# A change to a kernel

A Trainium2 kernel in Tile. Each change is traced through the code before it is run; then its result is given, and at the end why.

## The inputs

From the reference program:

~~~python
kernel_name = 'mk_adj_resnorm_d4_adj_64_2a66e1'
~~~

The reference program's inputs, by name, type and shape:

~~~text
x: float32 [8, 2048, 64]
adj: int32 [2048, 2048]
L0_gnn_W: float32 [64, 64]
L0_gnn_a: float32 [128, 1]
L0_gnn_node_weights: float32 [2048]
L0_gnn_node_bias: float32 [2048]
L0_gnn_ln_gamma: float32 [64]
L0_gnn_ln_beta: float32 [64]
L1_gnn_W: float32 [64, 64]
L1_gnn_a: float32 [128, 1]
L2_gnn_W: float32 [64, 64]
L2_gnn_a: float32 [128, 1]
L3_gnn_w0: float32 [1, 1]
L3_gnn_b0: float32 [1]
L3_gnn_wa: float32 [64]
L3_gnn_ba: float32 [64]
~~~

## The kernel

This version passes the check below. Parts that the changes do not touch are left out, as marked.

~~~python
from contextlib import ExitStack
import concourse.bass as bass
import concourse.tile as tile
from concourse import mybir
from concourse.masks import make_identity
from concourse._compat import with_exitstack
F32 = mybir.dt.float32
BF16 = mybir.dt.bfloat16
U8 = mybir.dt.uint8
FP8 = mybir.dt.float8e4
I32 = mybir.dt.int32
AF = mybir.ActivationFunctionType
ALU = mybir.AluOpType
AX = mybir.AxisListType
P = 128
# ... lines 16 to 20 left out
BOTTOM = -86.0
TOP = 65.0
SPAN = 160.0
LSE_UP = 75.0
S_MAX = (40.0, 15.5)
S2_SPAN = 600.0
L3_SPAN = 140.0
HEADROOM = 70.0
X_MAX = 7.9375
MASKED = -1.0e30
L1_MASKED = -1.0e9
@with_exitstack
def gnn4_kernel(ctx: ExitStack, tc: tile.TileContext, t, out):
    nc = tc.nc
    x_in, adjT = t["x"], t["adjT"]
    B, N, F = x_in.shape
    K = N // P
# ... lines 38 to 44 stand in the diff
    small = ctx.enter_context(tc.tile_pool(name="small", bufs=2))
    tmp = ctx.enter_context(tc.tile_pool(name="tmp", bufs=1))
    dram = ctx.enter_context(tc.tile_pool(name="dram", bufs=2, space=bass.MemoryType.DRAM))
    psA = ctx.enter_context(tc.tile_pool(name="psA", bufs=2, space=PSUM))
    pm = ctx.enter_context(tc.tile_pool(name="pm", bufs=2, space=PSUM))
    class InOrder:
        def __init__(self, engine):
            self.engine = engine
        def __getattr__(self, name):
            f = getattr(self.engine, name)
            def call(*args, **kwargs):
                ins = f(*args, **kwargs)
                tc.keep_in_program_order(ins)
                return ins
            return call
    class Slots:
        def __init__(self, n):
            self.n = n
            self.queue = []
        def take(self, n=1):
            me = object()
            self.queue.append(me)
            while self.n < n or self.queue[0] is not me:
                yield 1
            self.queue.pop(0)
            self.n -= n
        def give(self, n=1):
            self.n += n
    pm_slots = Slots(2)
    class Banks:
        shared = False
        pool = None
        stack = None
        @classmethod
        def use(cls, name, bufs):
            if cls.stack is not None:
                cls.stack.close()
            cls.stack = ExitStack()
            cls.pool = cls.stack.enter_context(tc.tile_pool(name=name, bufs=bufs, space=PSUM))
        @classmethod
        def share(cls):
            yield from pm_slots.take()
            cls.shared = True
        @classmethod
        def width(cls):
            return 1 if cls.shared or cls.busy else 2
        busy = 0
    Banks.use("ps0", 4)
    ctx.callback(lambda: Banks.stack.close())
    xT_slots, h_slots, sq_slots, e_slots, v_slots, pl_slots, oT_slots = (
        Slots(1) for _ in range(7)
    )
    vf_slots, nd_slots, o_slots, lo_slots = (Slots(2) for _ in range(4))
    pe, dve, act, pool = (InOrder(e) for e in (nc.tensor, nc.vector, nc.scalar, nc.gpsimd))
    def psum(name):
        return pm.tile([P, 512], F32, tag="pm", name=name)
    def bc_f(v, n=K, f=F):
        return v[:, :, None].to_broadcast([P, n, f])
    def bc_k(v, n=K, f=F):
        return v[:, None, :].to_broadcast([P, n, f])
    ident = consts.tile([P, P], F32, name="ident")
    make_identity(nc, ident)
    ones = consts.tile([P, P], F32, name="ones")
    nc.gpsimd.memset(ones, 1.0)
    mhalf = consts.tile([P, K], F32, name="mhalf")
    nc.gpsimd.memset(mhalf, -0.5)
    class Rows:
        def __init__(self, tile_, unit):
            self.t = tile_
            self.unit = unit
# ... lines 115 to 137 left out
    work = ctx.enter_context(tc.tile_pool(name="work", bufs=2))
    early_ = ExitStack()
    early = early_.enter_context(tc.tile_pool(name="early", bufs=3))
# ... lines 141 to 145 left out
    nodes_r = early.tile([2 * K, P], F32, tag="rt", name="nodes_r", bufs=1)
    nc.scalar.dma_start(nodes_r[:K], t["L0_gnn_node_weights"].rearrange("(k p) -> k p", p=P))
    nc.scalar.dma_start(nodes_r[K:], t["L0_gnn_node_bias"].rearrange("(k p) -> k p", p=P))
    w0 = early.tile([P, F], F32, tag="w0", name="w0", bufs=1)
    for h in range(2):
        nc.scalar.dma_start(w0[h * F : (h + 1) * F], t["L0_gnn_W"])
    a0 = early.tile([P, 2, F], F32, tag="a0", name="a0", bufs=1)
# ... lines 153 to 164 left out
    wm = early.tile([P, 1], F32, tag="wm", name="wm", bufs=1)
    dve.tensor_reduce(wm, w0, AX.X, ALU.add)
    dve.tensor_scalar(wm, wm, 1.0 / F, None, ALU.mult)
    w0s = early.tile([P, F2], F32, tag="w0s", name="w0s", bufs=1)
    dve.tensor_scalar(w0s[:, :F], w0, wm, None, ALU.subtract)
    ga = early.tile([P, 2, F], F32, tag="ga", name="ga", bufs=1)
# ... lines 171 to 180 left out
    edge = consts.tile([P, K, N], FP8, name="edge")
    te = consts.tile([P, K, NB], BF16, name="te")
# ... lines 183 to 193 left out
    def load_raw(jb):
        if jb in AT_W:
            r = work.tile([P, N], I32, tag="w", name=f"raw_{jb}", bufs=4)
            nc.sync.dma_start(r, adjT[jb * P : (jb + 1) * P])
            raws[jb] = [r[:, : N // 2], r[:, N // 2 :]]
        elif jb < K:
            raws[jb] = []
            for h in range(2):
                r = early.tile([P, N // 2], I32, tag="raw", name=f"raw_{jb}_{h}", bufs=4)
                nc.sync.dma_start(
                    r, adjT[jb * P : (jb + 1) * P, h * (N // 2) : (h + 1) * (N // 2)]
                )
                raws[jb].append(r)
    def mask(p, jb):
        for h in range(2):
            dve.tensor_scalar(
                edge[:, jb, h * (N // 2) : (h + 1) * (N // 2)],
# ... lines 211 to 214 left out
        elif jb >= 10:
            load_raw(jb + 2)
        if jb == K2:
# ... lines 218 to 222 left out
        for ib in range(K):
            pe.matmul(
                p[:, 2 * ib : 2 * ib + 2],
                lhsT=edge[:, jb, ib * P : (ib + 1) * P],
# ... lines 227 to 232 left out
    def empties(p):
# ... lines 234 to 244 left out
        q = Banks.pool.tile([P, 512], F32, tag="b", name="p_empty")
# ... lines 246 to 250 left out
    for jb in range(4):
        load_raw(jb)
    load_x(1)
    for jb in range(4, 6):
        load_raw(jb)
    ident2 = consts.tile([P, F], F32, name="ident2")
    lse_up = consts.tile([P, 1], F32, name="lse_up")
    nc.gpsimd.memset(lse_up, LSE_UP)
# ... lines 259 to 267 left out
    s_top = consts.tile([P, 2, B], F32, name="s_top")
# ... lines 269 to 273 left out
    def softplus(f, y, src):
        act.activation(y, src, AF.Abs, scale=l3c[:, 0:1], bias=l3c[:, 1:2])
        act.activation(y, y, AF.Exp, scale=-1.0)
        yield 1
        act.activation(y, y, AF.Ln, bias=1.0)
        act.activation(f, src, AF.Relu, scale=l3c[:, 0:1], bias=l3c[:, 1:2])
# ... lines 280 to 282 left out
    for layer in range(3):
        rs = early.tile([P, F1], F32, tag="rs_w", name=f"rs_{layer}")
        last = early.tile([P, F], F32, tag="last", name=f"last_{layer}")
        rs_w.append(rs)
        last_w.append(last)
# ... lines 288 to 291 left out
        else:
            a_cols.append(
                early.tile([F, 2], F32, tag="a_col", name=f"a_col_{layer}", bufs=2)
# ... lines 295 to 321 left out
    def constants():
        for layer in range(3):
            rs, last = rs_w[layer], last_w[layer]
            rr = early.tile([P, F1], F32, tag="rr", name=f"rr_{layer}", bufs=2)
# ... lines 326 to 341 left out
            RH.append(rh)
            if layer == 0:
                AS.append(None)
                continue
            yield from pm_slots.take()
# ... lines 347 to 349 left out
            rt = early.tile([F, P], F32, tag="rt", name=f"rt_{layer}", bufs=1)
            dve.tensor_copy(rt, p[:F, :P])
            pm_slots.give()
            yield from pm_slots.take()
# ... lines 354 to 361 left out
            pm_slots.give()
            AS.append(as_)
# ... lines 364 to 366 left out
        yield from softplus(fext, small.tile([P, 2], F32, tag="sp", name="sp_ext", bufs=1), ext)
# ... lines 368 to 377 left out
    def inv_std(st, n, name, centered=False):
        s1, s2 = st[:, 0], st[:, 1]
        w = small.tile([P, 2, n], F32, tag="isw", name=f"isw_{name}", bufs=4)
        var, q = w[:, 0], w[:, 1]
        if centered:
            dve.tensor_scalar(var, s2, 1.0 / F, LN_EPS, ALU.mult, ALU.add)
        else:
            dve.scalar_tensor_tensor(q, s1, 1.0 / (F * F), s1, ALU.mult, ALU.mult)
            dve.scalar_tensor_tensor(var, s2, 1.0 / F, q, ALU.mult, ALU.subtract)
            pool.tensor_scalar(var, var, LN_EPS, None, ALU.add)
        pool.tensor_tensor(s2, var, mhalf[:, :n], ALU.pow)
        yield 3 if now[0] < 2 else 2
        if not centered:
            dve.scalar_tensor_tensor(s1, s1, -1.0 / F, s2, ALU.mult, ALU.mult)
    def stats(y, n, name):
        st = small.tile([P, 2, n], F32, tag="st", name=f"st_{name}", bufs=4)
        yield from sq_slots.take()
# ... lines 395 to 397 left out
        yield 2 if now[0] < 2 else 1
        dve.tensor_reduce(st[:, 1], sq, AX.X, ALU.add)
        sq_slots.give()
        yield from inv_std(st, n, name)
        return st[:, 0], st[:, 1]
    def transposed(xT, sums, src, name):
        g0 = 0
        while g0 < 2:
            width = Banks.width()
            ps = []
            yield from pm_slots.take(width)
            for g in range(g0, min(g0 + width, 2)):
# ... lines 410 to 415 left out
                ps.append((g, p))
# ... lines 417 to 424 left out
            pm_slots.give(width)
# ... lines 426 to 431 left out
    def exponentials(sc, s1, s2, s, layer, b, n):
        sc.e = small.tile([P, 3, K], F32, tag="se", name=f"se_{n}", bufs=B + 1)
        for i, v, scale in ((0, s1, 1.0 - ALPHA), (1, s2, ALPHA - 1.0), (2, s2, 1.0)):
            act.activation(sc.e[:, i], v, AF.Exp, scale=scale)
# ... lines 436 to 444 left out
    def mean_pieces(sc, total, n):
        m = small.tile([P, F], F32, tag="mean", name=f"mean_{n}", bufs=3)
        act.activation(m, total, AF.Copy, scale=1.0 / N)
        pm_slots.give()
        a = sc.mean = small.tile([P, F], BF16, tag="mean3", name=f"mean3_{n}", bufs=B + 1)
        for i in range(2):
            act.copy(a, m)
# ... lines 452 to 454 left out
        act.copy(a, m)
        sc.whole = True
    def in_psum(layer, b):
        return layer < 2 and (layer, b) != (0, 0)
    def rows_term(sc, p, n, layer, b):
        if in_psum(layer, b):
            r = small.tile([K, P], F32, tag="rT", name=f"rT_{n}", bufs=1)
            act.copy(r, p)
            r3 = small.tile([K, 3, P], BF16, tag="rT3", name=f"rT3_{n}", bufs=1)
            for i in range(3):
                pool.tensor_copy(r3[:, i], r)
                if i < 2:
                    pool.tensor_tensor(r, r, r3[:, i], ALU.subtract)
            sc.row = dram.tile([3, K, P], BF16, tag="row3_d", name=f"row3_d_{n}", bufs=B + 1)
            nc.sync.dma_start(sc.row.rearrange("m k p -> k m p"), r3)
            return
        rT = small.tile([K, P], F32, tag="rT", name=f"rT_{n}", bufs=1)
        act.copy(rT, p)
        sc.row = dram.tile([K, P], F32, tag="row_d", name=f"row_d_{n}", bufs=B + 1)
# ... lines 474 to 480 stand in the diff
            act.activation(
                xs[:, k],
                x[:, k],
                AF.Identity,
                scale=nodes[:, k : k + 1],
                bias=nodes[:, K + k : K + k + 1],
            )
            if k % step == step - 1:
                yield 1
        yield from xT_slots.take()
        xT = tmp.tile([P, K2, P], F32, tag="xT", name=f"xT_{b}")
        sums = small.tile([P, 2], F32, tag="sums", name=f"sums_{b}", bufs=4)
        yield from transposed(xT, sums, xs, n)
        yield from h_slots.take()
        h = tmp.tile([P, K, F2], F32, tag="h", name=f"h_{b}")
        g0 = 0
        while g0 < 4:
            width = Banks.width()
            ps = []
            yield from pm_slots.take(width)
            for g in range(g0, min(g0 + width, 4)):
# ... lines 502 to 506 left out
                        rhs=w0c.rearrange("p h f -> p (h f)"),
                        start=True,
                        stop=True,
                    )
                ps.append((g, p))
            yield 1
            for g, p in ps:
                act.copy(
                    h[:, 4 * g : 4 * g + 4, :], p[:, : 4 * F2].rearrange("p (k f) -> p k f", f=F2)
                )
            pm_slots.give(width)
            g0 += width
        xT_slots.give()
        yield from sq_slots.take()
        sq = tmp.tile([P, K, F], F32, tag="sq", name=f"sq_h_{b}")
        act.activation(sq, h[:, :, :F], AF.Square)
        yield 2
# ... lines 524 to 530 stand in the diff
        sc = S[0, b] = Scores()
        s = small.tile([P, 2, K], F32, tag="s0", name=f"s_{n}")
        dve.tensor_tensor(
            s, h[:, :, F:].rearrange("p k w -> p w k"), bc_k(rs, 2, K), ALU.mult
        )
        dve.tensor_tensor(s, s, bc_f(s_off, 2, K), ALU.add)
        exponentials(sc, s[:, 0], s[:, 1], s, 0, b, n)()
        yield from pm_slots.take()
        p = psum(f"p_r_{n}")
        pe.transpose(p[:K, :P], sc.e[:, 0], ident)
        yield 1
        rows_term(sc, p[:K, :P], n, 0, b)
        pm_slots.give()
        y = rows_tile(early, "y", f"y_{b}")
        for k in range(K):
            act.activation(y.block(k), h[:, k, :F], AF.Copy, scale=rs[:, k : k + 1])
            if k % step == step - 1 and k < K - 1:
# ... lines 548 to 555 left out
        yield from pm_slots.take()
        p = psum(f"p_mean_{n}")
        pe.matmul(p[:, :F], lhsT=ones, rhs=h[:, 0, :F], start=True, stop=True)
        h_slots.give()
        yield 1
        yield from mean_pieces(sc, p[:, :F], n)
    def scores(layer, b):
        n = f"{layer}_{b}"
        sc = S[layer, b] = Scores()
        yield from xT_slots.take()
        xT = tmp.tile([P, K2, P], F32, tag="xT", name=f"xTv_{n}")
        sums = small.tile([P, 2], F32, tag="sums", name=f"sumsv_{n}", bufs=4)
        yield from transposed(xT, sums, V[layer, b].v, f"{n}v")
        yield from pm_slots.take()
        p = psum(f"p_s_{n}")
        pool.tensor_tensor(sums[:, 0:1], sums[:, 0:1], sums[:, 1:2], ALU.add)
        for q in range(K2):
            pe.matmul(
                p[:, 4 * q : 4 * q + 4], lhsT=xT[:, q], rhs=AS[layer], start=True, stop=True
            )
            if q == K2 // 2 - 1 and now[0] < 2:
                yield 1
        s = p[:, : 4 * K2].rearrange("p (q r w) -> p w q r", r=2, w=2)
        pe.matmul(
            p[:, 64 : 64 + F],
            lhsT=sums[:, 0:1].to_broadcast([P, P]),
            rhs=ident2,
            start=True,
            stop=True,
        )
# ... lines 586 to 595 stand in the diff
            act.copy(s1.rearrange("p w (q r) -> p w q r", r=2), s)
            top = exponentials(sc, s1[:, 0], s1[:, 1], s1, layer, b, n)
            bg.add(mean_pieces(sc, p[:, 64 : 64 + F], n), begun=True)
            yield from pm_slots.take()
            p = psum(f"p_r_{n}")
            pe.transpose(p[:K, :P], sc.e[:, 0], ident)
            yield 1
            top()
            rows_term(sc, p[:K, :P], n, layer, b)
            pm_slots.give()
    def ready(layer, b):
        return (layer, b) in V and hasattr(S.get((layer, b)), "row")
    def prepare(layer, b):
# ... lines 609 to 617 stand in the diff
        (nc.scalar if n == "0_0" else nc.sync).dma_start(
# ... lines 619 to 625 stand in the diff
    def spread(layer, b):
        sc = S[layer, b]
        sc.r = Banks.r
        for c in range(NCH):
            sl = slice(c * 512, (c + 1) * 512)
# ... lines 631 to 650 stand in the diff
        yield from pm_slots.take()
        p = psum(f"p_lim_{nm}")
        pe.matmul(
            p[:, : 2 * NB],
            lhsT=lt.to_broadcast([2 * NB, P]),
            rhs=ident[: 2 * NB, : 2 * NB],
            start=True,
# ... lines 658 to 669 stand in the diff
        dve.tensor_scalar(sc[:, 0], sc[:, 3], SPAN, 1.0 / SPAN, ALU.max, ALU.mult)
        dve.reciprocal(sc[:, 1], sc[:, 0])
        dve.tensor_scalar(sc[:, 2], sc[:, 3], ALPHA, -80.0, ALU.mult, ALU.add)
        dve.tensor_scalar(sc[:, 2], sc[:, 2], 0.0, 40.0, ALU.max, ALU.min)
        dve.scalar_tensor_tensor(
# ... lines 675 to 690 stand in the diff
        )
# ... lines 692 to 698 stand in the diff
        Banks.busy += 1
        p = psum(f"p_lse_{nm}")
        for ib in range(K):
            for jb in range(K):
# ... lines 703 to 714 stand in the diff
            LN2 / (1 << 23),
            -127.0 * LN2,
            ALU.mult,
            ALU.add,
        )
        slots.give()
        Banks.busy -= 1
        dve.tensor_tensor(am, am, bc_k(half_ldeg, NB, K), ALU.subtract)
        dve.tensor_tensor(am, am, bc_f(sc[:, 0], NB, K), ALU.mult)
        dve.tensor_scalar(am, am, -1.0, TOP, ALU.mult, ALU.add)
        dve.scalar_tensor_tensor(
            tt, s[:, 0], 1.0 - ALPHA, bc_f(sc[:, 3], NB, K), ALU.mult, ALU.add
        )
        dve.tensor_tensor(am, am, tt, ALU.min)
        yield 1
        yield from pm_slots.take()
        p = psum(f"p_am_{nm}")
        pe.transpose(p[: NB * K, :P], am.rearrange("p b k -> p (b k)"), ident)
        amT = small.tile([NB * K, P], F32, tag="amT", name=f"amT_{nm}", bufs=1)
        yield 1
        act.copy(amT, p[: NB * K, :P])
        pm_slots.give()
        rows_d = dram.tile([NB * K, P], F32, tag="rows_d", name=f"rows_d_{nm}")
        nc.sync.dma_start(rows_d, amT)
        for i, b in enumerate(bs):
            S[2, b].row = rows_d[i * K : (i + 1) * K, :]
        yield 1
    class Unit:
        pass
    def unit(layer, b):
        u = Unit()
        u.layer, u.b, u.n = layer, b, f"{layer}_{b}"
        u.s = S[layer, b]
        u.acc = [psA.tile([P, 512], F32, tag="acc", name=f"acc_{u.n}_{c}") for c in range(2)]
        return u
# ... lines 750 to 756 stand in the diff
        )
# ... lines 758 to 764 stand in the diff
        )
        ahead[b, jb, c] = e
    def attend(u, jb, last):
        s = u.s
        if u.layer < 2:
            w = work.tile([P, N], F32, tag="w", name=f"w_{u.n}_{jb}", bufs=4)
            parts = 2 if jb in (0, K - 1) and in_psum(u.layer, u.b) else 1
            for c in range(parts):
                sl = slice(c * (N // parts), (c + 1) * (N // parts))
                dve.scalar_tensor_tensor(
                    w[:, sl],
                    s.r[:, sl],
                    s.e[:, 1, jb : jb + 1],
                    edge[:, jb, sl],
                    ALU.max,
                    ALU.mult,
                )
        else:
# ... lines 783 to 785 left out
            for c in range(2):
# ... lines 787 to 791 left out
                elif (u.b + 1, 0) in ahead:
# ... lines 793 to 797 left out
            pe.matmul(
                sums[c],
                lhsT=s.v[:, jb, :],
                rhs=w[:, c * 512 : (c + 1) * 512],
                start=(jb == 0),
                stop=False,
            )
        if jb == K - 1:
            assert s.whole
            for c in range(NCH):
                rows = slice(32 * c, 32 * c + 3)
                pe.matmul(sums[c], lhsT=s.mean[rows], rhs=emptyT[rows], start=False, stop=True)
    def finish(u):
        layer, b = u.layer, u.b
        yield from oT_slots.take()
        oT = tmp.tile([P, 2, 512], F32, tag="oT", name=f"oT_{u.n}")
        for c in range(2):
            act.copy(oT[:, c], u.acc[c])
        if layer == 0:
            hb = early.tile([P, K, F], F32, tag="hb", name=f"hb_{u.n}", bufs=1)
            for sl, y in V[0, b].parts:
                pool.tensor_tensor(
                    hb[:, :, sl], y, bc_k(gamma[:, sl], K, y.shape[2]), ALU.mult
                )
        yield 1
        yield from o_slots.take()
        o = tmp.tile([P, K, F], F32, tag="o", name=f"o_{u.n}", bufs=2)
        o5 = o.rearrange("p (c h s) f -> p c s h f", c=2, h=2)
        done = 0
        while done < 4:
            width = Banks.width()
            ps = []
            yield from pm_slots.take(width)
            for i in range(done, min(done + width, 4)):
                c, s0 = i // 2, 2 * (i % 2)
                p = psum(f"p_o_{u.n}_{c}_{s0}")
                for s in range(2):
                    k = s0 + s
# ... lines 836 to 842 left out
                ps.append((c, s0, p))
            done += width
            if done >= 4:
                oT_slots.give()
# ... lines 847 to 857 left out
                    )
                    continue
                for s in range(2):
                    for h in range(2):
                        act.activation(
                            o5[:, c, s0 + s, h],
                            p4[:, s, h, :F],
                            AF.Copy,
                            scale=den[:, s, h : h + 1],
                        )
            pm_slots.give(width)
        if layer == 2:
            for sl, x in x_cur[b].parts:
                dve.scalar_tensor_tensor(o[:, :, sl], o[:, :, sl], 0.0, x, ALU.max, ALU.add)
            yield 1
        else:
            yield 1
            if layer == 0:
                pool.tensor_tensor(o, o, hb, ALU.add)
                yield 2
            yield from e_slots.take()
            e = tmp.tile([P, K, F], F32, tag="e", name=f"eh_{u.n}")
            act.activation(e, o, AF.Relu, scale=-1.0)
            act.activation(e, e, AF.Exp, scale=-1.0)
            yield 1
            for sl, x in x_cur[b].parts:
                pool.tensor_tensor(
                    e[:, :, sl], e[:, :, sl], x, ALU.add
                )
            act.activation(o, o, AF.Relu)
            yield 1
            pool.tensor_tensor(o, o, e, ALU.add)
            e_slots.give()
            yield 2
        nm, rs = yield from stats(o, K, f"x_{u.n}")
        xn = Rows(x_cur[b].t, layer < 2)
        if layer == 2:
            dve.tensor_tensor(o, o, bc_f(rs), ALU.mult)
            dve.tensor_tensor(xn.v, o, bc_f(nm), ALU.add)
        else:
            yield 1
            for k in range(K):
                act.activation(
                    xn.block(k), o[:, k], AF.Identity, scale=rs[:, k : k + 1], bias=nm[:, k : k + 1]
# ... lines 902 to 905 left out
        o_slots.give()
# ... lines 907 to 913 left out
    now = [0, 0]
    def l3_mean(q, i, fs, n):
        yield from pm_slots.take()
# ... lines 917 to 920 left out
        dve.tensor_scalar(q.fm[i], p[:, :F], 1.0 / N, -1.0, ALU.mult, ALU.add)
        pm_slots.give()
    def l3_features(b):
        if b % 2 == 0:
            q = Pair()
            q.bs, q.n, q.fm, q.ready = [b, b + 1], f"{b}", {}, 0
            pairs.append(q)
# ... lines 928 to 931 left out
        yield from vf_slots.take()
        yield from e_slots.take()
        yield from h_slots.take()
# ... lines 935 to 937 left out
        e_slots.give()
# ... lines 939 to 945 left out
        act.activation(v[:, :, 1], v[:, :, 1], AF.Exp)
        yield 1
        dve.tensor_tensor(v[:, :, 0], f, v[:, :, 1], ALU.mult)
        h_slots.give()
        yield 1
        if i == 0:
            if b == B - 2:
                while now[0] < 3:
                    yield 1
                q.v = [
                    work.tile([P, K, 2, 2, F], BF16, tag="w", name=f"v{m}_{q.n}", bufs=4)
                    for m in range(3)
                ]
            else:
                yield from v_slots.take()
# ... lines 961 to 964 left out
        else:
            while not hasattr(q, "v"):
                yield 1
        act.copy(q.v[0][:, :, i], v)
# ... lines 969 to 972 left out
        act.copy(q.v[1][:, :, i], v)
        yield 1
        eng.tensor_tensor(q.v[2][:, :, i], v, q.v[1][:, :, i], ALU.subtract)
        vf_slots.give()
# ... lines 977 to 979 left out
    def l3_products():
        while len(pairs) == 0 or pairs[0].ready < 2:
            yield 1
        yield from Banks.share()
        for m in range(B // 2):
            while pairs[m].ready < 2:
                yield 1
            q = pairs[m]
            for ib in range(K):
                if ib % K4 == 0:
                    yield from nd_slots.take()
                    q.nd = late.tile(
                        [P, K4, 2, 2, F], F32, tag="nd", name=f"nd_{q.n}_{ib}", bufs=2
                    )
                alone = now[0] == 3
                if alone:
                    p = Banks.pool.tile([P, 1024], F32, tag="b", name=f"p_l3_{q.n}_{ib}")
                else:
                    yield from pl_slots.take()
                    p = psum(f"p_l3_{q.n}_{ib}")
                p = p[:, : 4 * F]
                for jb in range(K):
                    for v in q.v:
                        pe.matmul(
                            p,
                            lhsT=edge[:, jb, ib * P : (ib + 1) * P],
# ... lines 1006 to 1009 left out
                    if jb % K2 == K2 - 1:
                        yield 1
                act.activation(
                    q.nd[:, ib % K4],
                    p.rearrange("p (b i f) -> p b i f", b=2, i=2),
                    AF.Identity,
                    bias=empty[:, ib : ib + 1],
                )
                if not alone:
                    pl_slots.give()
                if ib % K4 == K4 - 1:
                    bg.add(l3_finish(q, ib // K4, q.nd))
            if m < B // 2 - 1:
                v_slots.give()
    def l3_finish(q, r, nd):
# ... lines 1025 to 1027 left out
        yield from e_slots.take()
        e = tmp.tile([P, K4, 2, F], F32, tag="e", name=f"e_{n}")
        for i, b in enumerate(q.bs):
# ... lines 1031 to 1035 left out
        yield from lo_slots.take()
        o = late.tile([P, K4, 2, F], F32, tag="lo", name=f"o_{n}", bufs=2)
        eng = pool if now[0] < 3 else dve
        eng.tensor_tensor(o, num, den, ALU.mult)
        nd_slots.give()
        eng.tensor_tensor(o, o, e, ALU.add)
        e_slots.give()
        yield 2 if now[0] < 3 else 1
        rows = o.rearrange("p k b f -> p (k b) f")
        nm, rs = yield from stats(rows, 2 * K4, n)
        eng = pool if now[0] < 3 else dve
        eng.tensor_tensor(rows, rows, bc_f(rs, 2 * K4), ALU.mult)
        eng.tensor_tensor(rows, rows, bc_f(nm, 2 * K4), ALU.add)
        for i, b in enumerate(q.bs):
            nc.sync.dma_start(
                out[b, r * K4 * P : (r + 1) * K4 * P].rearrange("(k p) f -> p k f", p=P),
                o[:, :, i],
            )
        lo_slots.give()
    class Streams:
        def __init__(self):
            self.all = []
        def add(self, gen, begun=False):
            self.all.append([gen, next(gen) if begun else 0])
        def step(self):
            for st in list(self.all):
                if st[1] > 0:
                    st[1] -= 1
                    continue
                try:
                    st[1] = next(st[0]) - 1
                except StopIteration:
                    self.all.remove(st)
# ... lines 1069 to 1083 stand in the diff
    masks = 0
    first = features0(0)
    plan = {1: 1, 2: 1, 3: 1, 4: 1, 7: 2, 8: 2, 9: 1}
    for i, _ in enumerate(first):
        for _ in range(plan.get(i, 0)):
            mask(p_deg, masks)
            masks += 1
        if i == 6:
            bg.add(features0(1))
        if i > 6:
            bg.step()
        if ready(0, 0):
            break
    prepare(0, 0)
    for layer in range(3):
        load_constants(layer)
    bg.all.append([first, 0])
    flag = consts.tile([1, 1], I32, name="flag")
    def flags():
        for layer in range(2):
            dve.tensor_scalar(s_top[:, layer], s_top[:, layer], -S_MAX[layer], None, ALU.add)
        top = small.tile([P, 2], F32, tag="top", name="top")
        dve.tensor_reduce(top[:, 0:1], s_top, AX.XY, ALU.max)
        yield 1
        yield from pm_slots.take()
        p = psum("p_top")
        pe.transpose(p[:1, :P], top[:, 0:1], ident)
        yield 1
        dve.tensor_reduce(top[0:1, 1:2], p[:1, :P], AX.X, ALU.max)
        pm_slots.give()
        dve.tensor_tensor(beyond[0:1, :], beyond[0:1, :], top[0:1, 1:2], ALU.max)
        dve.tensor_scalar(flag, beyond[0:1, :], 0.0, None, ALU.is_gt)
    begin = {0: 2, 1: 3, 4: 4, 5: 5, 6: 6, 8: 7}
    for n, (layer, b) in enumerate(todo):
# ... lines 1118 to 1123 stand in the diff
        u = unit(layer, b)
        now[:] = layer, n
        nxt = todo[n + 1] if n + 1 < len(todo) else None
        done = nxt is None
        def first_exponentials():
            for chunk in range(2):
                if nxt is not None and nxt[0] == 2 and (nxt[1], 0) in ahead:
                    if (nxt[1], 0, chunk) not in ahead:
                        exponential(nxt[1], chunk)
        def handover():
# ... lines 1134 to 1145 stand in the diff
            if n == 0:
                while masks < min(K, 9 + jb):
                    mask(p_deg, masks)
                    masks += 1
                    if masks == K:
                        empties(p_deg)
            attend(u, jb, handover)
            if jb == K - 1:
                end = [lambda u=u: finish(u)]
                if layer < 2:
# ... lines 1156 to 1163 stand in the diff
                done = True
            if done and nxt is not None and nxt[0] == 2 and jb >= K - 2:
                clamp(*nxt, jb - (K - 2))
            if layer == 0 and jb == 2 and 6 <= b + 4 < B:
                load_x(b + 4)
            if n == 0 and jb == 3:
                bg.add(constants())
            if jb == (1 if n < 2 else 4) and n in begin:
                bg.add(features0(begin[n]))
            bg.step()
        while not done:
            bg.step()
            if ready(*nxt):
                prepare(*nxt)
                done = True
                if nxt[0] == 2:
                    clamp(*nxt, 0)
                    clamp(*nxt, 1)
        handover()
    now[0] = 3
# ... lines 1184 to 1186 left out
def general_kernel(ctx: ExitStack, tc: tile.TileContext, t, out):
    nc = tc.nc
    x_in, adj = t["x"], t["adj"]
    B, N, F = x_in.shape
    K = N // P
    K2 = K // 2
    NCH = N // 512
    PSUM = bass.MemoryType.PSUM
    consts = ctx.enter_context(tc.tile_pool(name="consts", bufs=1))
    xpool = ctx.enter_context(tc.tile_pool(name="xpool", bufs=B + 1))
    small = ctx.enter_context(tc.tile_pool(name="small", bufs=2))
# ... lines 1198 to 1219 left out
    for layer in range(3):
# ... lines 1221 to 1225 left out
        W2.append(w)
# ... lines 1227 to 1231 left out
        a_bc.append(a)
# ... lines 1233 to 1250 left out
    for half in range(2):
        rows = slice(half * F, (half + 1) * F)
# ... lines 1253 to 1259 left out
    no_edge_T = consts.tile([P, K, N], U8, name="no_edge_T")
# ... lines 1261 to 1263 left out
    edge = masks.tile([P, K, N], U8, name="edge")
    with tc.tile_pool(name="load", bufs=2) as load:
        anyn = load.tile([P, K], F32, name="anyn", bufs=1)
        for ib in range(K):
            raw = load.tile([P, N], I32, tag="raw", name=f"raw_{ib}", bufs=3)
            nc.sync.dma_start(raw, adj[ib * P : (ib + 1) * P, :])
            if 0 < ib < B:
                load_x(ib)
            m = load.tile([P, N], BF16, tag="m", name=f"m_{ib}")
            nc.vector.tensor_scalar(m, raw, 0.0, None, ALU.is_gt)
            nc.scalar.copy(edge[:, ib, :], m)
            nc.vector.tensor_reduce(anyn[:, ib : ib + 1], m, AX.X, ALU.max)
            for half in range(2):
                pt = ps.tile([P, K2, P], BF16, tag="ps", name=f"pt_{ib}_{half}")
                for k in range(K2):
                    jb = half * K2 + k
                    nc.tensor.transpose(pt[:, k, :], m[:, jb * P : (jb + 1) * P], ident_h)
                dst = no_edge_T[:, half * K2 : (half + 1) * K2, ib * P : (ib + 1) * P]
                if half == 0:
                    nc.vector.tensor_scalar(dst, pt, -1.0, 1.0, ALU.mult, ALU.add)
                else:
                    nc.scalar.activation(dst, pt, AF.Copy, scale=-1.0, bias=1.0)
        nc.vector.tensor_scalar(empty, anyn, -1.0, 1.0, ALU.mult, ALU.add)
    for b in range(K, B):
# ... lines 1288 to 1305 left out
    rows = gat.enter_context(tc.tile_pool(name="rows", bufs=2))
    work = gat.enter_context(tc.tile_pool(name="work", bufs=2))
    def transpose_pairs(src, name, post):
        for g in range(K2 // 4):
# ... lines 1310 to 1314 left out
    def along_free(dst, v, name, bias=None):
        for c in range(NCH):
            p = psum(f"p_{name}_{c}")
            for k in range(4):
                ib = 4 * c + k
                nc.tensor.transpose(
                    p[:, k * P : (k + 1) * P], v[:, ib : ib + 1].to_broadcast([P, P]), ident
                )
            d = dst[:, c * 512 : (c + 1) * 512]
            if bias is None:
                nc.scalar.copy(d, p)
            else:
                nc.scalar.activation(d, p, AF.Identity, bias=bias)
    class Unit:
        pass
    def features(layer, b):
        u = Unit()
        u.layer, u.b, u.n = layer, b, f"{layer}_{b}"
# ... lines 1333 to 1340 left out
        h = work.tile([P, K, F + 1], F32, tag="h", name=f"h_{u.n}")
# ... lines 1342 to 1344 left out
        def product(g, pT):
            xT = work.tile([P, 512], F32, tag="xT", name=f"xT_{u.n}_{g}")
# ... lines 1347 to 1356 left out
            nc.scalar.copy(
# ... lines 1358 to 1366 left out
        s = small.tile([P, 2, K], F32, tag="s", name=f"s_{u.n}")
        u.s1, u.s2 = s[:, 0, :], s[:, 1, :]
        for i, v in ((0, u.s1), (1, u.s2)):
# ... lines 1370 to 1372 left out
        lc = small.tile([P, 2], F32, tag="lc", name=f"lc_{u.n}")
        nc.vector.tensor_reduce(lc[:, 0:1], u.s2, AX.X, ALU.max)
        nc.vector.tensor_reduce(lc[:, 1:2], u.s2, AX.X, ALU.min, negate=True)
        p = psum(f"p_lim_{u.n}")
        for i in range(2):
            nc.tensor.transpose(
                p[:, i * P : (i + 1) * P], lc[:, i : i + 1].to_broadcast([P, P]), ident
            )
        u.lim = small.tile([P, 3], F32, tag="lim", name=f"lim_{u.n}")
        nc.vector.tensor_reduce(
            u.lim[:, 0:2], p[:, : 2 * P].rearrange("p (i q) -> p i q", i=2), AX.X, ALU.max
        )
        nc.vector.tensor_add(u.lim[:, 2:3], u.lim[:, 0:1], u.lim[:, 1:2])
        u.top0 = small.tile([P, K], F32, tag="top0", name=f"top0_{u.n}")
        nc.vector.tensor_scalar(u.top0, empty, u.lim[:, 2:3], None, ALU.mult)
        u.top = small.tile([P, K], F32, tag="top", name=f"top_{u.n}")
        u.s2row = rows.tile([P, N], F32, tag="s2row", name=f"s2row_{u.n}", bufs=1)
        along_free(u.s2row, u.s2, f"s2_{u.n}", bias=u.lim[:, 1:2])
        if layer != 1:
            u.s2b = small.tile([P, K], F32, tag="s2b", name=f"s2b_{u.n}")
            nc.vector.tensor_scalar(u.s2b, u.s2, ALPHA, None, ALU.mult)
# ... lines 1394 to 1399 left out
            nc.vector.tensor_scalar(u.hmean, p[:, :F], 1.0 / N, None, ALU.mult)
        return u
    def row_top(u, ib):
        junk = rows.tile([P, N], F32, tag="junk", name=f"junk_{u.n}_{ib}", bufs=1)
        nc.vector.tensor_tensor(junk, u.s2row, edge[:, ib, :], ALU.mult)
        nc.vector.tensor_reduce(u.top[:, ib : ib + 1], junk, AX.X, ALU.max)
        nc.vector.tensor_tensor(
            u.top[:, ib : ib + 1], u.top[:, ib : ib + 1], u.top0[:, ib : ib + 1], ALU.max
        )
    def row_terms(u):
        m = small.tile([P, K], F32, tag="m", name=f"m_{u.n}")
        q = small.tile([P, K], F32, tag="q", name=f"q_{u.n}")
        nc.vector.scalar_tensor_tensor(q, u.top, u.lim[:, 1:2], u.s1, ALU.subtract, ALU.add)
        nc.vector.scalar_tensor_tensor(m, q, ALPHA, q, ALU.mult, ALU.max)
        u.ra = rows.tile([P, N], F32, tag="ra", name=f"ra_{u.n}")
        u.rb = rows.tile([P, N], F32, tag="rb", name=f"rb_{u.n}")
# ... lines 1416 to 1428 left out
    def attend(u, jb):
        w = work.tile([P, N], F32, tag="w", name=f"w_{u.n}_{jb}", bufs=3)
        s2 = u.s2[:, jb : jb + 1]
        hole = no_edge_T[:, jb, :]
        if u.layer == 1:
            nc.scalar.activation(w, u.ra, AF.Identity, bias=s2)
# ... lines 1435 to 1437 left out
        else:
            nc.scalar.activation(w, u.rb, AF.Identity, bias=u.s2b[:, jb : jb + 1])
            nc.vector.scalar_tensor_tensor(w, u.ra, s2, w, ALU.add, ALU.max)
            nc.vector.scalar_tensor_tensor(w, hole, MASKED, w, ALU.mult, ALU.add)
        nc.scalar.activation(w, w, AF.Exp)
# ... lines 1443 to 1450 left out
    def finish(u):
        o = tmp.tile([P, K, F], F32, tag="y", name=f"o_{u.n}")
        for c in range(NCH):
            oT = work.tile([F + 1, 512], F32, tag="oT", name=f"oT_{u.n}_{c}")
            nc.scalar.copy(oT, u.acc[c][: F + 1, :])
# ... lines 1456 to 1475 left out
        else:
# ... lines 1477 to 1479 left out
            nc.scalar.activation(e, e, AF.Exp)
# ... lines 1481 to 1486 left out
    todo = [(layer, b) for layer in range(3) for b in range(B)]
    u = features(*todo[0])
    for ib in range(K):
        row_top(u, ib)
    row_terms(u)
    for i in range(len(todo)):
        nxt = features(*todo[i + 1]) if i + 1 < len(todo) else None
        for k in range(K):
            attend(u, k)
            if nxt is not None:
                row_top(nxt, k)
        finish(u)
        if nxt is not None:
            row_terms(nxt)
        u = nxt
# ... lines 1502 to 1504 left out
    for b in range(B):
        y = l3.tile([P, K2, P], F32, tag="fa", name=f"f_{b}")
        r = l3.tile([P, K2, P], F32, tag="fb", name=f"r_{b}", bufs=1)
        def post(g, p, y=y, r=r):
            src = p.rearrange("p (k q) -> p k q", k=4)
            sl = slice(4 * g, 4 * g + 4)
            nc.scalar.activation(y[:, sl], src, AF.Abs, scale=l3c[:, 0:1], bias=l3c[:, 1:2])
            nc.vector.tensor_scalar(r[:, sl], src, l3c[:, 0:1], l3c[:, 1:2], ALU.mult, ALU.add)
        transpose_pairs(x_cur[b], f"x3_{b}", post)
        nc.scalar.activation(y, y, AF.Exp, scale=-1.0)
        nc.scalar.activation(y, y, AF.Ln, bias=1.0)
# ... lines 1516 to 1525 left out
        fm = l3.tile([P, F], F32, tag="fmean", name=f"fmean_{b}", bufs=B)
        nc.vector.tensor_scalar(fm, p[:, P : P + F], 1.0 / N, None, ALU.mult)
# ... lines 1528 to 1535 left out
        nc.scalar.activation(r, r, AF.Exp, bias=sh)
        nc.vector.tensor_tensor(y, y, r, ALU.mult)
        v = l3.tile([P, K, 2, F], F32, tag="V", name=f"V_{b}", bufs=B)
        V[b] = v
        for i, src in ((0, y), (1, r)):
            for g in range(K2 // 4):
# ... lines 1542 to 1548 left out
                else:
                    nc.scalar.copy(d, s)
    for c in range(NCH):
        em = []
        for jb in range(K):
# ... lines 1554 to 1557 left out
            em.append(e)
        ks = slice(4 * c, 4 * c + 4)
        for b in range(B):
# ... lines 1561 to 1570 left out
            nc.scalar.copy(oT, acc)
# ... lines 1572 to 1635 left out
~~~

## The check

Each version is built for the chip and then run in the instruction-level simulator with its race detector on. The run must end, and the outputs must be finite and agree with the reference within bounds. A version can fail by a data race, a semaphore race, a deadlock, NaN or inf, wrong values, a read of memory that it has not written, or a refusal by the build. The simulator fills memory that was never written with NaN and refuses most reads of bytes that still belong to an earlier tile. Tile gives a tile its slot at its first write; tiles of one tag take their slots in the order in which the code first writes them, while other ready work may be reordered; a deadlock over slots is found when the kernel is built.

## Change 1, to the kernel above

~~~diff
--- before.py
+++ after.py
@@ -38,7 +38,9 @@
     K2 = K // 2
     F1 = F + 1
     NCH = N // 512
-    NB = 4
+    HALF = 4
+    GROUPS = ((0, 1, 2, 3), (4, 5), (6, 7))
+    NB = max(map(len, GROUPS))
     PSUM = bass.MemoryType.PSUM
     consts = ctx.enter_context(tc.tile_pool(name="consts", bufs=1))
     xpool = ctx.enter_context(tc.tile_pool(name="xpool", bufs=B))
@@ -474,7 +476,7 @@
         (nc.scalar if n == "0_0" else nc.sync).dma_start(sc.row, rT)
     def features0(b):
         n = f"0_{b}"
-        step = K2 if b < NB else 4
+        step = K2 if b < HALF else 4
         x = x_cur[b].v
         xs = early.tile([P, K, F], F32, tag="xs", name=f"xs_{b}", bufs=1)
         for k in range(K):
@@ -524,7 +526,7 @@
         st = small.tile([P, 2, K], F32, tag="st", name=f"st_h_{b}", bufs=4)
         dve.tensor_reduce(st[:, 1], sq, AX.X, ALU.add)
         sq_slots.give()
-        if b >= NB:
+        if b >= HALF:
             yield 1
         yield from inv_std(st, K, f"h_{b}", centered=True)
         rs = st[:, 1]
@@ -586,10 +588,12 @@
         xT_slots.give()
         yield 1 if b == B - 1 else 2
         if layer == 2:
-            g = groups2[b // NB]
-            if b % NB == 0:
-                g.s = small.tile([P, 2, NB, K], F32, tag="s", name=f"s_{n}", bufs=1)
-            act.copy(g.s[:, :, b % NB].rearrange("p w (q r) -> p w q r", r=2), s)
+            g, i = group_of[b]
+            if i == 0:
+                g.s = small.tile(
+                    [P, 2, len(g.bs), K], F32, tag="s", name=f"s_{n}", bufs=len(GROUPS)
+                )
+            act.copy(g.s[:, :, i].rearrange("p w (q r) -> p w q r", r=2), s)
             bg.add(mean_pieces(sc, p[:, 64 : 64 + F], n), begun=True)
         else:
             s1 = small.tile([P, 2, K], F32, tag="s0", name=f"s_{n}")
@@ -609,9 +613,10 @@
         n = f"{layer}_{b}"
         sc = S[layer, b]
         if in_psum(layer, b):
-            sc.r3 = work.tile([P, 2 * N], BF16, tag="row", name=f"row3_{n}")[:3, :N]
+            both = work.tile([P, 2 * N], BF16, tag="row", name=f"row3_{n}")
+            sc.r3 = both[:3, :N]
             nc.sync.dma_start(sc.r3, sc.row.rearrange("m k p -> m (k p)"))
-            sc.v = early.tile([P, K, F], F32, tag="pv", name=f"pv_{n}", bufs=2)
+            sc.v = both[:, N:].bitcast(F32).rearrange("p (k f) -> p k f", k=K)
             pool.tensor_tensor(sc.v, V[layer, b].v, bc_f(sc.e[:, 2]), ALU.mult)
             return
         sc.r = work.tile([P, N], F32, tag="row", name=f"row_{n}")
@@ -619,7 +624,7 @@
             sc.r, bass.AP(tensor=sc.row.tensor, offset=sc.row.offset, ap=[[0, P], [1, N]])
         )
         if layer < 2:
-            sc.v = early.tile([P, K, F], F32, tag="pv", name=f"pv_{n}", bufs=2)
+            sc.v = early.tile([P, K, F], F32, tag="pv", name=f"pv_{n}", bufs=1)
             pool.tensor_tensor(sc.v, V[layer, b].v, bc_f(sc.e[:, 2]), ALU.mult)
         else:
             sc.v = V[layer, b].v
@@ -631,20 +636,26 @@
             pe.matmul(sc.r[:, sl], lhsT=ones3, rhs=sc.r3[:, sl], start=True, stop=True)
     class Group:
         pass
-    groups2 = [Group() for _ in range(B // NB)]
+    groups2, group_of = [], {}
+    for bs in GROUPS:
+        g = Group()
+        g.bs = bs
+        groups2.append(g)
+        group_of.update((b, (g, i)) for i, b in enumerate(bs))
     def group(gi):
-        bs = list(range(gi * NB, (gi + 1) * NB))
         g = groups2[gi]
+        bs = g.bs
+        NB = len(bs)
         nm = f"g{gi}"
         s = g.s
-        lc = small.tile([P, 2, NB], F32, tag="lc", name=f"lc_{nm}")
+        lc = small.tile([P, 2, NB], F32, tag="lc", name=f"lc_{nm}", bufs=len(GROUPS))
         dve.tensor_reduce(lc[:, 0], s[:, 1], AX.X, ALU.max)
         dve.tensor_reduce(lc[:, 1], s[:, 1], AX.X, ALU.min, negate=True)
         yield from pm_slots.take()
         p = psum(f"p_lc_{nm}")
         pe.transpose(p[: 2 * NB, :P], lc.rearrange("p a b -> p (a b)"), ident)
         yield 1
-        lt = small.tile([2 * NB, 1], F32, tag="lt", name=f"lt_{nm}")
+        lt = small.tile([2 * NB, 1], F32, tag="lt", name=f"lt_{nm}", bufs=len(GROUPS))
         dve.tensor_reduce(lt, p[: 2 * NB, :P], AX.X, ALU.max)
         pm_slots.give()
         yield 1
@@ -658,12 +669,12 @@
             stop=True,
         )
         yield 1
-        lim = small.tile([P, 2, NB], F32, tag="lim", name=f"lim_{nm}")
+        lim = small.tile([P, 2, NB], F32, tag="lim", name=f"lim_{nm}", bufs=len(GROUPS))
         dve.tensor_copy(lim, p[:, : 2 * NB].rearrange("p (a b) -> p a b", a=2))
         pm_slots.give()
-        sc = small.tile([P, 4, NB], F32, tag="sc", name=f"sc_{nm}")
+        sc = small.tile([P, 4, NB], F32, tag="sc", name=f"sc_{nm}", bufs=len(GROUPS))
         dve.tensor_tensor(sc[:, 3], lim[:, 0], lim[:, 1], ALU.add)
-        far = small.tile([P, 2], F32, tag="far", name=f"far_{nm}")
+        far = small.tile([P, 2], F32, tag="far", name=f"far_{nm}", bufs=len(GROUPS))
         dve.tensor_reduce(far[:, 0:1], sc[:, 3], AX.X, ALU.max)
         dve.tensor_scalar(far[:, 0:1], far[:, 0:1], -S2_SPAN, None, ALU.add)
         dve.tensor_tensor(beyond, beyond, far[:, 0:1], ALU.max)
@@ -675,16 +686,16 @@
             sc[:, 3], lim[:, 0], 1.0 - ALPHA, sc[:, 2], ALU.mult, ALU.add
         )
         yield 1
-        g.s2 = small.tile([P, NB, K], F32, tag="s2", name=f"s2_{nm}")
+        g.s2 = small.tile([P, NB, K], F32, tag="s2", name=f"s2_{nm}", bufs=len(GROUPS))
         dve.tensor_tensor(g.s2, s[:, 1], bc_f(lim[:, 0], NB, K), ALU.subtract)
         tt = small.tile([P, NB, K], F32, tag="tt", name=f"tt_{nm}", bufs=1)
         dve.tensor_tensor(tt, g.s2, bc_f(sc[:, 1], NB, K), ALU.mult)
         act.activation(
-            te.rearrange("p k b -> p b k"), tt, AF.Exp, bias=lse_up
-        )
-        g.hi = small.tile([P, NB, K], F32, tag="hi", name=f"hi_{nm}")
+            te[:, :, :NB].rearrange("p k b -> p b k"), tt, AF.Exp, bias=lse_up
+        )
+        g.hi = small.tile([P, NB, K], F32, tag="hi", name=f"hi_{nm}", bufs=len(GROUPS))
         dve.tensor_scalar(g.hi, g.s2, -1.0, CAP, ALU.mult, ALU.add)
-        g.lo = small.tile([P, NB, K], F32, tag="lo", name=f"lo_{nm}")
+        g.lo = small.tile([P, NB, K], F32, tag="lo", name=f"lo_{nm}", bufs=len(GROUPS))
         dve.tensor_scalar(g.lo, g.s2, -1.0, BOTTOM, ALU.mult, ALU.add)
         dve.scalar_tensor_tensor(
             tt, g.s2, ALPHA - 1.0, bc_f(sc[:, 2], NB, K), ALU.mult, ALU.add
@@ -692,7 +703,7 @@
         dve.tensor_tensor(g.lo, g.lo, tt, ALU.max)
         yield 1
         am = small.tile([P, NB, K], F32, tag="am", name=f"am_{nm}", bufs=1)
-        while now[1] < 3 * NB:
+        while now[1] < 9:
             yield 1
         slots = pm_slots
         yield from slots.take()
@@ -703,12 +714,12 @@
                 pe.matmul(
                     p[:, NB * ib : NB * (ib + 1)],
                     lhsT=edge[:, jb, ib * P : (ib + 1) * P],
-                    rhs=te[:, jb, :],
+                    rhs=te[:, jb, :NB],
                     start=(jb == 0),
                     stop=(jb == K - 1),
                 )
-            if ib % 2:
-                yield 1 if gi else 2
+            if ib % 4 == 3 if gi == 2 else ib % 2:
+                yield 1
         dve.tensor_scalar(
             am.rearrange("p b k -> p k b"),
             p[:, : NB * K].bitcast(I32).rearrange("p (k b) -> p k b", b=NB),
@@ -750,7 +761,7 @@
     ahead = {}
     def clamp(layer, b, jb):
         s = S[layer, b]
-        i, g = b % NB, groups2[b // NB]
+        g, i = group_of[b]
         w = work.tile([P, N], F32, tag="w", name=f"w_{layer}_{b}_{jb}", bufs=4)
         pool.tensor_scalar(
             w, s.r, g.hi[:, i, jb : jb + 1], g.lo[:, i, jb : jb + 1], ALU.min, ALU.max
@@ -758,7 +769,7 @@
         ahead[b, jb] = w
     def exponential(b, chunk):
         jb, c = divmod(chunk, 2)
-        i, g = b % NB, groups2[b // NB]
+        g, i = group_of[b]
         e = Banks.pool.tile([P, 1024], F32, tag="b", name=f"e_{b}_{jb}_{c}")
         act.activation(
             e, ahead[b, jb][:, c * 1024 : (c + 1) * 1024], AF.Exp, bias=g.s2[:, i, jb : jb + 1]
@@ -1069,15 +1080,18 @@
         def run(self):
             while self.all:
                 self.step()
-    assert B == 2 * NB
+    assert B == 2 * HALF
     def chain(*gens):
         for g in gens:
             if isinstance(g, int):
                 yield g
             else:
                 yield from g()
-    todo = [(layer, b) for half in (0, NB) for layer in (0, 1) for b in range(half, half + NB)]
-    todo += [(2, b) for b in range(B)]
+    todo = [(layer, b) for layer in (0, 1) for b in range(HALF)]
+    todo += [(0, b) for b in range(HALF, B)]
+    todo += [(2, 0), (2, 1)]
+    todo += [(1, b) for b in range(HALF, B)]
+    todo += [(2, b) for b in range(2, B)]
     bg = Streams()
     late = None
     p_deg = Banks.pool.tile([P, 512], F32, tag="b", name="p_deg")
@@ -1118,6 +1132,7 @@
         if (layer, b) == (2, 1):
             early_.close()
             late = ctx.enter_context(tc.tile_pool(name="late", bufs=1))
+        if (layer, b) == (2, 2):
             bg.add(l3_products())
         if (layer, b) == (2, 5):
             bg.add(flags())
@@ -1134,12 +1149,12 @@
             if not done or nxt is None or S[nxt].__dict__.get("begun"):
                 return
             if in_psum(*nxt):
-                if n == 0:
-                    Banks.use("psR", 1)
-                    Banks.r = Banks.pool.tile([P, N], F32, tag="b", name="r")
+                if not in_psum(layer, b):
+                    Banks.use(f"psR{n}", 1)
+                    Banks.r = Banks.pool.tile([P, N], F32, tag="b", name=f"r_{n}")
                 spread(*nxt)
-            elif nxt == (2, 0):
-                Banks.use("psE", 2)
+            elif layer < 2:
+                Banks.use(f"psE{n}", 2)
             S[nxt].begun = True
             first_exponentials()
         for jb in range(K):
@@ -1156,8 +1171,8 @@
                     end += [2 if now[0] < 2 else 1, lambda layer=layer, b=b: scores(layer + 1, b)]
                 else:
                     end += [1, lambda b=b: l3_features(b)]
-                if layer == 1 and b % NB == NB - 1:
-                    end += [lambda b=b: group(b // NB)]
+                if layer == 1 and b == group_of[b][0].bs[-1]:
+                    end += [lambda g=group_of[b][0]: group(groups2.index(g))]
                 bg.add(chain(*end), begun=True)
             elif not done and jb >= 10 and ready(*nxt):
                 prepare(*nxt)
~~~

### Trace

1. Hunks in order.
- `NB = max(map(len, GROUPS))` stays 4. `HALF = 4` replaces it in `features0`.
- `scores` for layer 2 sizes `g.s` by group, tag `s`, 3 bufs.
- `prepare` puts row pieces and `sc.v` into one `row` tile. Tag `pv` drops to 1 buf.
- `group` takes 4, 2 and 2 batches, with tags `lc`, `lt`, `lim`, `sc`, `far`, `s2`, `hi`, `lo` at 3 bufs. `te` is sliced, the gate is `now[1] < 9`, and the yields change.
- `clamp` and `exponential` index through `group_of`.
- `todo` is reordered and `l3_products` moves to (2,2).
- `handover` switches PSUM pools at each change of kind. Group starts are tied to the last batch of a group.

2. New order: n=0..3 is (0,0..3), n=4..7 is (1,0..3), n=8..11 is (0,4..7), n=12,13 is (2,0),(2,1), n=14..17 is (1,4..7), n=18..23 is (2,2..7). That is 24 units, each once. (1,4) follows (0,4), and (2,4) follows (1,4).

3. Does the merged `row` tile hold both parts? With N=2048, `[P, 2 * N]` BF16 is 8192 bytes. `both[:3, :N]` is bytes 0..4095 of three partitions. `both[:, N:]` is bytes 4096..8191, which as F32 is 1024 elements. x_in's F is 64 by the `[h * F : (h + 1) * F]` halves of P, so K*F = 1024. The shape [P,16,64] fits and the start is 4-byte aligned. The DMA writes the three rows and `pool.tensor_tensor(sc.v, ...)` writes all of v, both before `spread` and `attend`. The operands are in SBUF, so GpSimd may do this.

4. Does the longer life of that tile block a slot? `row` has two slots. Unit n holds one until its last matmul. `prepare` of n+1 (jb >= 10 of n) takes the other. `prepare` of n+2 comes after unit n's last read in the code. There is no cycle. `pv` has one user, (0,0), so one buffer suffices.

5. PSUM: psA 2 banks, pm 2 banks, leaving 4. `psR{n}` is one [P,2048] F32, 8 KiB, 4 banks. `psE{n}` is two [P,1024], 4 banks. `Banks.use` closes the old pool first.
Switches: n=0 (0,0) to (0,1) gives psR0. n=11 to (2,0) gives psE11. n=12 to (2,1) gives no switch. n=13 to (1,4) is `not in_psum(2,1)`, giving psR13. n=14..16 keep r. n=17 to (2,2) gives psE17. Each `spread` reads the current `Banks.r`.

6. Could unit (2,1) prefetch exponentials of (2,2) into the pool about to close? The visible test is `(u.b + 1, 0) in ahead`. `clamp` of the next unit runs only with `nxt[0] == 2`, and nxt is (1,4), so key (2,0) is absent. `first_exponentials` has the same guard. At n=17 the clamps of (2,2) run at jb 14 and 15, and psE17 is opened before `first_exponentials`. The place where `attend` calls `last` for layer 2 is left out; the final `handover()` does come after the unit.

7. Is anything of `early` used after its close, now at n=13 with four layer-1 units to come? `hb` is taken in the begun step of `finish(0,7)` and read a few steps later within n=12. `sc.v` for (1,4..7) no longer lives there, which the `prepare` hunk settles. `finish(1,b)` skips `hb` by `if layer == 0`. `xs`, `y` and `rs_w` belong to features and constants, finished earlier. The pool of `as_`, read by `scores(2,4..7)`, is left out.

8. Group tiles. `s` has 3 slots for 3 groups, all of which can be live, and none needs reuse. Sharing a tag among widths 4 and 2 is allowed by the max size. `tt`, `am` and `amT` have one slot each. Their last readers lie inside the same `group` call, and group 1 starts after (1,5), much later than group 0.
`te[:, :, :NB]` is written for exactly the columns that `te[:, jb, :NB]` reads. Reuse of `te` is an ordinary tracked dependency.
Matmul groups in `p_lse` run one after another on disjoint columns `NB * ib`. A later start clears bits of completed sums only, and the Trainium skill's PSUM page says bits, not data, are cleared. The extraction reads `NB * K` columns, all written.

9. `rows_d` keeps the pool's `bufs=2` for three groups. The last read of group 0's `rows_d` is `prepare(2,3)` in n=18. Suppose the g2 write were traced earlier: the read for (2,3) depends on neither it nor `amT`. `nc.sync` is not wrapped by `InOrder`. The reader can go, so no cycle. The chain finish(1,7), scores(2,7), group 2 also needs well over one unit of steps.

10. `mean3` has B+1 = 9 slots. At n=11 the live tiles are at most (2,0..3), (1,4..6) and (0,7), 8 in all. After n=11 (1,7) replaces (0,7). After that fewer are live. `se` is not used by layer 2, so it is looser.

11. Gate `now[1] < 9`: group 0 sums at n=9, roughly 8 yields, and is ready before n=11 jb 10. Group 1 serves (2,4) at n=20 and begins during n=17. Group 2 serves (2,6) at n=22, with finish from n=18 and the group during n=19 and 20. Otherwise `while not done` steps the streams until ready.

12. Slot queue around `Banks.share`, the sharp point. Pair 0 is ready long before n=18, so `share` asks on the first step of n=18. A `finish` that computes `width()` = 2 while share waits in the queue would queue behind it, and once share keeps a slot `take(2)` never succeeds. Is that reached? `finish(1,7)` begins taking slots at jb 0 of n=18. Its width depends on `Banks.busy`.
Estimate for group 1: finish(1,5) takes about 15 steps from n=16, scores(2,5) about 10, limits about 5. The sums therefore fall near the end of n=17 and into n=18. While `busy` is 1, width is 1, and share then only takes its turn. If the sums fall outside, `finish(1,7)` takes 2, share queues, and the second round computes 2 behind it, a hang in the build. The margin is a few steps, and lines 847 to 857 with some of the yields are left out, so it cannot be decided exactly.

13. Space. `early` loses 4096 bytes. `small` gains 512 for `s` twice (1024), 256 each for `s2`, `hi`, `lo`, and small padding, below 3 KiB. With `early` open the sum shrinks. With `late` open it grows by that amount; the total cannot be formed from the printed lines.

14. Mixed phases: `l3_features(0)` and `(1)` run beside layer-1 units. `late` exists from the start of n=13, before either takes a tile. `v_slots` is held until products at n=18, and pair 1 waits only then. No layer-1 stream needs `v_slots`.

15. Weighing: no certain fault found. The riskiest new access is `sc.v` inside the `row` tile, closed by the disjoint halves `both[:3, :N]` and `both[:, N:]`. The remaining risks are the slot queue at n=18 (a hang) and space under `late`. A pass is forecast.

Verdict before the run: it passes the check (chance of passing: 68 in 100).

### Result

The version deadlocked.

~~~text
DeadlockException: Deadlock detected!
Tile hb_0_6_4099 (needed by I-4100, InstTensorTensor from kernel.py::58) is waiting for a slot of tag 'hb' of pool 'early' (bufs=1); all of that tag's slots are held by hb_0_5_3614.
Tile p_o_0_6_0_2_4151 (needed by I-4152, InstMatmult from kernel.py::58) is waiting for a slot of tag 'pm' of pool 'pm' (bufs=2); all of that tag's slots are held by p_am_g0_4131, p_o_0_6_0_0_4148.
If the tiles on a line above must be live at the same time, raise bufs= for their tag or give some of them another tag.
  line 1645, in kernel: with _tile.TileContext(nc) as tc:
~~~

## Trying a fix

I-4100 is `finish(0,6)`'s Pool write of `hb_0_6`; tag `hb` has one slot, held by `hb_0_5`, whose last reader is `pool.tensor_tensor(o, o, hb, ALU.add)` in `finish(0,5)`. Pool keeps program order, so a reader traced after I-4100 never runs. `oT_slots` is given before that add, so it does not separate them. The gate `now[1] < 9` and the new `todo` likely set this off: group 0's sums now hold a `pm` slot and force width 1 beside `finish(0,5)`. The second line, `p_am_g0` and `p_o_0_6_0_0` before `p_o_0_6_0_2`, is likely the follow-on of ACT waiting for Pool. The repair needs a slot count from write to last read. Taken after the `oT` copies, it frees `acc` promptly; a second buffer would cost 4096 bytes.

~~~diff
--- before.py
+++ after.py
@@ -98,4 +98,5 @@
     )
     vf_slots, nd_slots, o_slots, lo_slots = (Slots(2) for _ in range(4))
+    hb_slots = Slots(1)
     pe, dve, act, pool = (InOrder(e) for e in (nc.tensor, nc.vector, nc.scalar, nc.gpsimd))
     def psum(name):
@@ -826,4 +827,5 @@
             act.copy(oT[:, c], u.acc[c])
         if layer == 0:
+            yield from hb_slots.take()
             hb = early.tile([P, K, F], F32, tag="hb", name=f"hb_{u.n}", bufs=1)
             for sl, y in V[0, b].parts:
@@ -886,4 +888,5 @@
             if layer == 0:
                 pool.tensor_tensor(o, o, hb, ALU.add)
+                hb_slots.give()
                 yield 2
             yield from e_slots.take()
~~~

The write of `hb_0_6` is now traced after the add that frees `hb_0_5`. The holder already has its `o` slot and has given `oT`, so no count cycle arises, and no bytes are added. `finish(0,6)` goes on later and holds `oT` longer; `finish(0,7)` must still copy its `acc` in time and read `hb` before `early` closes. The queue around `Banks.share` and the space under `late` stay unproved, which keeps the chance moderate. Chance of passing: 60 in 100.

The patched version deadlocked.

~~~text
DeadlockException: Deadlock detected!
Tile row_2_5_7965 (needed by I-7966, InstDMACopy from kernel.py::624) is waiting for a slot of tag 'row' of pool 'work' (bufs=2); all of that tag's slots are held by row_2_3_6599, row_2_4_7347.
Tile oT_2_2_6927 (needed by I-6928, InstTensorCopy from kernel.py::58) is waiting for a slot of tag 'oT' of pool 'tmp' (bufs=1); all of that tag's slots are held by oT_1_7_5906.
Tile acc_2_3_0_6882 (needed by I-6892, InstMatmult from kernel.py::58) is waiting for a slot of tag 'acc' of pool 'psA' (bufs=2); all of that tag's slots are held by acc_2_2_0_5927, acc_2_2_1_5928.
If the tiles on a line above must be live at the same time, raise bufs= for their tag or give some of them another tag.
  line 1648, in kernel: with _tile.TileContext(nc) as tc:
~~~

### A second try, on top of the first

The first fault is gone; a second shows. Matmul I-6892 of unit (2,3) waits for `acc`, held by `acc_2_2`; their reader, `finish(2,2)`'s copy I-6928, waits for `oT_1_7`. `finish(1,7)`'s last reads of it must be traced after I-6892, so PE, in program order, never reaches them. The `row` line follows from this. `finish(1,7)` is thus over a unit late: `l3_products`, added at (2,2), keeps one of two `pm` slots, and group 1's sums likely hold the other. The change put (2,2) directly behind (1,7). Starting the products at (2,4) leaves `finish(1,7)` and `finish(2,2)` that slot. `share` also sets `shared` too late: a `take(2)` queued behind it never succeeds (step 12), so the flag goes first.

~~~diff
--- before.py
+++ after.py
@@ -86,6 +86,6 @@
         @classmethod
         def share(cls):
+            cls.shared = True
             yield from pm_slots.take()
-            cls.shared = True
         @classmethod
         def width(cls):
@@ -1136,5 +1136,5 @@
             early_.close()
             late = ctx.enter_context(tc.tile_pool(name="late", bufs=1))
-        if (layer, b) == (2, 2):
+        if (layer, b) == (2, 4):
             bg.add(l3_products())
         if (layer, b) == (2, 5):
~~~

Only some 36 instructions lie between the blocked matmul and the late copy, so a whole extra slot during n=18 and n=19 should bring `oT` back in time. Requests for two slots made before the flag stand ahead of `share`; later ones ask for one. More pairs are left for the phase after the loop, and group 2's sums may still starve `finish(2,3)` or `finish(2,4)` beside the products. Space under `late` was not refused so far. Chance of passing: 62 in 100.

The patched version passed the check.

The run confirms the `hb_slots` count and the second pair of edits together; neither edit of that pair was tested alone, and the patched version was not run on a chip. It cures both faults, the second by timing: nothing makes the `acc` copy precede the next unit's matmuls, a place to mend. It gives up the products beside (2,2) and (2,3). "over a unit late" is wrong: `oT` came back about a step late. What held the slots and for how long was partly guessed, as some yields are left out.

## Why change 1 failed

The rule comes from the code's `InOrder` wrapper and the message: a one-slot tile's next write must be traced after its last read when both sit on one in-order engine. Before the change the gate was `3 * NB` = 12, unit (1,4), so group 0's sums began only after the last layer-0 `finish` had started.

The second fault has the same form across two engines. PE runs in order, so a unit's first matmul may be traced only after the copy that frees `acc`, or at least after every PE read on which that copy depends. That copy needs the single `oT` slot, so the PE reads of `oT` in one `finish` must be traced before the first matmul of the second unit after its own, here those of `finish(1,7)` before the first matmul of (2,3). Before the change `l3_products` was added at (2,1), a unit after (2,0), which followed (1,7) directly, and so left `finish(1,7)` that unit.

On a chip. The build stops while the instructions are being ordered, so no program exists and nothing reaches a chip.

The trace in hindsight. Step 7 met the tag and closed it on timing: "`hb` is taken in the begun step of `finish(0,7)` and read a few steps later within n=12". It asked only whether `early` was still open, and never whether the next `finish` could write `hb` first. Comparing `oT_slots.give()` with the later add shows the gap.

Step 8 checked one-slot tags only inside `group`. Step 11 put group 0's sums at n=9 with roughly 8 yields, but used that only to show the group ready in time, not to see what it held from `finish(0,5)`. The n=9 was itself likely too early: that `finish` starts only at the last `jb` of n=9, and by the message's numbers the transpose that follows the sums comes just after the write of `hb_0_6`. The sums most likely ran during n=10.

Step 12 had the right place, `finish(1,7)` short of slots beside `share` and group 1's sums at n=18, but looked only for a `take(2)` that never succeeds. The run with `hb` guarded shows that delay alone was enough: `oT` came back too late for the `acc` copy. The endless wait that the step describes did not show in any run.

To carry over. When a change moves a background stream that holds shared PSUM slots, check every tile of a fully used tag, such as a `bufs=1` one, that neighbouring streams write or free on an in-order engine. Where its last read runs on the in-order engine of its next write, or depends on work traced later on that engine, the next write must be held back until that read or that work is traced. A different slot given back earlier does not do that, and neither does a stream that usually finishes in time.
